# A change to a kernel

A Trainium2 kernel in Tile for eight cores. Each change is traced through the code before it is run; then its result is given, and at the end why.

## The inputs

From the reference program:

~~~python
kernel_name = 'mk_flamingo_gated_d2_seqx_r4_b24d50'
~~~

The reference program's inputs, by name, type and shape, before any split over the cores:

~~~text
x: bfloat16 [8, 112, 1024]
ctx_4096: bfloat16 [8, 375, 1024]
g_xattn: bfloat16 [2]
g_ffn: bfloat16 [2]
L0_xattn_Wq: bfloat16 [1024, 4096]
L0_xattn_Wk: bfloat16 [1024, 1024]
L0_xattn_Wv: bfloat16 [1024, 1024]
L0_xattn_Wo: bfloat16 [4096, 1024]
L0_xattn_q_norm_w: bfloat16 [128]
L0_xattn_k_norm_w: bfloat16 [128]
L0_ffn_weight: bfloat16 [1024, 1024]
L1_xattn_Wq: bfloat16 [1536, 1024]
L1_xattn_Wk: bfloat16 [384, 1024]
L1_xattn_Wv: bfloat16 [384, 1024]
L1_xattn_Wo: bfloat16 [1024, 1536]
L1_ffn_A: bfloat16 [8, 16, 1024]
L1_ffn_B: bfloat16 [8, 1024, 16]
L1_ffn_Wr: bfloat16 [8, 1024]
L1_ffn_br: bfloat16 [8]
~~~

## The kernel

This version passes the check below.

~~~python
import concourse.bass as bass
from concourse import mybir
from concourse.kernels.custom_comms.operand import get_peer_info
from concourse.libnrt import ArmIdentity
from concourse.masks import make_identity
AF = mybir.ActivationFunctionType
ALU = mybir.AluOpType
AX = mybir.AxisListType
BF = mybir.dt.bfloat16
F32 = mybir.dt.float32
L0 = 16
X0 = 128
NQ = 112
NC_ = 375
NKV = NQ + NC_
D = 1024
G0 = 8
HD1 = 96
def input_shard_spec():
    b = ("core_a", "core_b", "hbm")
    return {"x": (b, None, None), "ctx_4096": (b, None, None)}
def _bcast_rows(ap, parts, n, offset=0):
    return bass.AP(tensor=ap.tensor, offset=ap.offset + offset, ap=[[0, parts], [1, n]])
def kernel(tc, ins, outs):
    nc = tc.nc
    x = ins["x"][0]
    ctx = ins["ctx_4096"][0]
    out = outs[0]
    v, s, t, gp, sp = nc.vector, nc.scalar, nc.tensor, nc.gpsimd, nc.sync
    with tc.sbuf_pool(name="const", bufs=1) as cp, \
         tc.sbuf_pool(name="w", bufs=1) as wp, \
         tc.sbuf_pool(name="act", bufs=1) as ap_, \
         tc.sbuf_pool(name="ring", bufs=2) as rp, \
         tc.psum_pool(name="ps", bufs=1) as pp:
        def psum(tag, bufs, shape=(128, 512), dt=F32, name=None):
            return pp.tile(list(shape), dt, tag=tag, bufs=bufs, name=name or tag)
        sched = tc.manual_schedule(engines={mybir.EngineType.PE, mybir.EngineType.DVE, mybir.EngineType.SP, mybir.EngineType.Pool, mybir.EngineType.Activation})
        sched.__enter__()
        sync_dep = mybir.DependencyInfo(mybir.DependencyClass.Sync, mybir.DependencyReason.DATA)
        wq_hist = []
        def wload(out_, in_, lag=3):
            d = gp.dma_start(out=out_, in_=in_)
            if len(wq_hist) >= lag:
                tc.add_manual_dep(d.ins, wq_hist[-lag].ins.name, sync_dep, reason="bound the queued weight traffic")
            if not wq_hist:
                tc.add_manual_dep(d.ins, x_load.ins.name, sync_dep, reason="the context goes first")
            wq_hist.append(d)
        RB = 12
        def wtile(shape, name, dt=BF):
            return wp.tile(shape, dt, tag="w0", bufs=RB, name=name)
        xT = ap_.tile([128, 8, NQ], BF, name="xT")
        hT = ap_.tile([128, 8, 512], BF, name="hT")
        xin = ap_.tile([128, 4, D], BF, tag="kvB", name="xin")
        crows = [128, 128, NC_ - 256]
        sp.dma_start(out=xin[:, 0:2, :], in_=ctx[0:256, :].rearrange("(j p) d -> p j d", p=128))
        x_load = sp.dma_start(out=xin[0:NQ, 3, :], in_=x[:, :])
        ident = cp.tile([128, 128], BF, name="ident")
        make_identity(nc, ident[:])
        g4 = cp.tile([128, 4], BF, name="g4")
        s.dma_start(out=g4[:, 0:2], in_=_bcast_rows(ins["g_xattn"][:], 128, 2))
        s.dma_start(out=g4[:, 2:4], in_=_bcast_rows(ins["g_ffn"][:], 128, 2))
        qkw = cp.tile([128, 2], BF, name="qkw")
        brb = cp.tile([NQ, 8], BF, name="brb")
        wr = cp.tile([8, D], BF, name="wr")
        wk_src = ins["L0_xattn_Wk"].rearrange("(k p) n -> p k n", p=128)
        wk0 = []
        for c in range(2):
            w_ = wtile([128, 8, 512], "wk0")
            for e in range(2):
                if (c, e) == (0, 0):
                    sp.dma_start(out=w_[:, :, 0:256], in_=wk_src[:, :, 0:256])
                    sp.dma_start(out=xin[0:crows[2], 2, :], in_=ctx[256:NC_, :])
                else:
                    wload(w_[:, :, 256 * e:256 * e + 256], wk_src[:, :, 512 * c + 256 * e:512 * c + 256 * e + 256], lag=8)
            wk0.append(w_)
            if c == 0:
                gp.dma_start(out=qkw[:, 0:1], in_=ins["L0_xattn_q_norm_w"][:].rearrange("(p o) -> p o", o=1))
                gp.dma_start(out=qkw[:, 1:2], in_=ins["L0_xattn_k_norm_w"][:].rearrange("(p o) -> p o", o=1))
        wq_src = ins["L0_xattn_Wq"].rearrange("(k p) n -> p k n", p=128)
        wo_src = ins["L0_xattn_Wo"].rearrange("(c p) n -> p c n", p=128)
        wqs, wos = {}, {}
        def load_wq(g):
            wq = wqs[g] = wtile([128, 8, 512], "wq")
            for e in range(2):
                wload(wq[:, :, 256 * e:256 * e + 256], wq_src[:, :, 512 * g + 256 * e:512 * g + 256 * e + 256])
        def load_wo(g):
            wo = wos[g] = wtile([128, 4, D], "wo")
            for e in range(2):
                wload(wo[:, 2 * e:2 * e + 2, :], wo_src[:, 4 * g + 2 * e:4 * g + 2 * e + 2, :])
        load_wq(0)
        wv0 = []
        wv_src = ins["L0_xattn_Wv"].rearrange("(k p) n -> p k n", p=128)
        for c in range(2):
            w_ = wtile([128, 8, 512], "wv0")
            for e in range(2):
                wload(w_[:, :, 256 * e:256 * e + 256], wv_src[:, :, 512 * c + 256 * e:512 * c + 256 * e + 256])
            wv0.append(w_)
            if c == 0:
                load_wq(1)
                load_wo(0)
        ones_mean = cp.tile([128, 128], BF, name="ones_mean")
        v.memset(ones_mean[:], 1.0 / D)
        ones = cp.tile([128, 128], BF, name="ones")
        v.memset(ones[:], 1.0)
        eps = cp.tile([128, 3], F32, name="eps")
        v.memset(eps[:, 0:1], 1e-5)
        v.memset(eps[:, 1:2], 1e-6)
        v.memset(eps[:, 2:3], 128.0 * 1e-6)
        tg = cp.tile([128, 4], F32, name="tg")
        s.activation(out=tg[:], in_=g4[:], func=AF.Tanh)
        s.preload_act_table_set("natural_log_exp_and_others")
        tg16 = cp.tile([128, 1], F32, name="tg16")
        wqk = cp.tile([128, 1], F32, name="wqk")
        identf = cp.tile([128, 128], F32, name="identf")
        P = [cp.tile([NQ, 4, 512], BF, name=f"P{i}") for i in range(3)]
        for p_ in P:
            v.memset(p_[:, :, 0:L0], 0.0)
            v.memset(p_[:, :, L0 + NKV:512], 0.0)
        v.memset(hT[:, :, 0:L0], 0.0)
        h1 = ap_.tile([128, 8, 128], BF, name="h1")
        v.memset(h1[:, :, 0:L0], 0.0)
        class LayerNorm:
            def mean(self, src, tag):
                mp = psum(tag, 1, name="mp")
                for k in range(8):
                    t.matmul(mp[:, 0:NQ], ones_mean[:], src[:, k, :], start=k == 0, stop=k == 7)
                self.xc = rp.tile([128, 8, NQ], BF, tag="xc", bufs=1, name="xc")
                v.tensor_tensor(out=self.xc[:], in0=src[:], in1=mp[:, 0:NQ].unsqueeze(1).broadcast_to([128, 8, NQ]), op=ALU.subtract)
                self.sq = rp.tile([128, 8, NQ], BF, tag="sq", bufs=1, name="sq")
                s.activation(out=self.sq[:], in_=self.xc[:], func=AF.Square)
            def var(self, tag):
                vp = psum(tag, 1, name="vp")
                for k in range(8):
                    t.matmul(vp[:, 0:NQ], ones_mean[:], self.sq[:, k, :], start=k == 0, stop=k == 7)
                lnv = rp.tile([128, NQ], F32, tag="lnv", bufs=1, name="lnv")
                s.activation(out=lnv[:], in_=vp[:, 0:NQ], func=AF.Ln, bias=eps[:, 0:1])
                self.rstd = rp.tile([128, NQ], F32, tag="rstd", bufs=1, name="rstd")
                s.activation(out=self.rstd[:], in_=lnv[:], func=AF.Exp, scale=-0.5)
            def normed(self, dst):
                v.tensor_tensor(out=dst, in0=self.xc[:], in1=self.rstd[:].unsqueeze(1).broadcast_to([128, 8, NQ]), op=ALU.mult)
        filler = []
        def fill(ns):
            while filler and ns > 0:
                cost, fn = filler.pop(0)
                fn()
                ns -= cost
        KT = ap_.tile([128, 8, 512], BF, tag="kvA", name="KT")
        V0 = ap_.tile([128, 4, D], BF, tag="kvB", name="V0")
        kps, ksqs = {}, {}
        def k_ctx(h, lo=0, hi=NC_):
            if lo == 0:
                kps[h] = psum("sc", 3, name="kp") if h % 5 < 3 else psum("o", 2, name="kp")
            for k in range(8):
                t.matmul(kps[h][:, NQ + lo:NQ + hi], wk0[h // 4][:, k, 128 * (h % 4):128 * (h % 4) + 128], hT[:, k, X0 + lo:X0 + hi], start=k == 0, stop=k == 7)
        def k_lat(h):
            kp = kps[h]
            for k in range(8):
                t.matmul(kp[:, 0:NQ], wk0[h // 4][:, k, 128 * (h % 4):128 * (h % 4) + 128], hT[:, k, L0:X0], start=k == 0, stop=k == 7)
            ksq = ksqs[h] = rp.tile([128, NKV], BF, tag="ksq", name="ksq")
            s.activation(out=ksq[:], in_=kp[:, 0:NKV], func=AF.Square)
        def k_norm(h):
            kp = kps[h]
            ss = psum(("q", "av")[h % 2], 1, name="ss")
            t.matmul(ss[:, 0:NKV], ones[:], ksqs[h][:], start=True, stop=True)
            rk = rp.tile([128, NKV], F32, tag="rk", name="rk")
            s.activation(out=rk[:], in_=ss[:, 0:NKV], func=AF.Ln, scale=1.0 / 128.0, bias=eps[:, 1:2])
            s.activation(out=rk[:], in_=rk[:], func=AF.Exp, scale=-0.5)
            v.scalar_tensor_tensor(out=KT[:, h, 0:NKV], in0=kp[:, 0:NKV], scalar=wqk[:], in1=rk[:], op0=ALU.mult, op1=ALU.mult)
        def queue_proj(cost, mm, evac, tag="fl", bufs=1):
            box = []
            def step(k):
                if k == 0:
                    box.append(psum(tag, bufs, name="flp"))
                mm(box[0], k)
                if k == 7:
                    evac(box[0])
            for k in range(8):
                filler.append((cost, lambda k=k: step(k)))
        tok = lambda j: slice(128 * j, min(128 * j + 128, L0 + NKV))
        rows_of = lambda j: min(128, L0 + NKV - 128 * j)
        def q_v0(j, c, tag, bufs):
            rows = rows_of(j)
            def mm(p_, k):
                t.matmul(p_[0:rows, :], hT[:, k, tok(j)], wv0[c][:, k, :], start=k == 0, stop=k == 7)
            def evac(p_):
                if c == 0 and j < 2:
                    v.tensor_copy(out=V0[0:rows, j, 0:512], in_=p_[0:rows, :])
                else:
                    s.copy(out=V0[0:rows, j, 512 * c:512 * c + 512], in_=p_[0:rows, :])
            queue_proj(263, mm, evac, tag, bufs)
        QTs, rqs, PTs = {}, {}, {}
        qps, qsqs, smx, ATs = {}, {}, {}, {}
        def q_proj(g, half):
            wq = wqs[g]
            if half == 0:
                qps[g] = psum("q", 1, name="qp")
            qp = qps[g]
            for h in (2 * half, 2 * half + 1):
                for k in range(8):
                    t.matmul(qp[:, NQ * h:NQ * h + NQ], wq[:, k, 128 * h:128 * h + 128], hT[:, k, L0:X0], start=k == 0, stop=k == 7)
            if half == 1:
                qsq = qsqs[g] = rp.tile([128, 4 * NQ], BF, tag="qsq", name="qsq")
                s.activation(out=qsq[:], in_=qp[:, 0:4 * NQ], func=AF.Square)
                QT = QTs[g] = rp.tile([128, 4 * NQ], BF, tag="QT", name="QT")
                v.tensor_copy(out=QT[:], in_=qp[:, 0:4 * NQ])
        def q_norm(g):
            qsq = qsqs[g]
            qn = psum("av", 1, name="qn")
            for h in range(4):
                t.matmul(qn[0:NQ, h:h + 1], qsq[:, NQ * h:NQ * h + NQ], ones[:, 0:1], start=True, stop=True)
            lnq = rp.tile([NQ, 4], F32, tag="lnq", name="lnq")
            s.activation(out=lnq[:], in_=qn[0:NQ, 0:4], func=AF.Ln, bias=eps[0:NQ, 2:3])
            rq = rqs[g] = rp.tile([NQ, 4], F32, tag="rq", name="rq")
            s.activation(out=rq[:], in_=lnq[:], func=AF.Exp, scale=-0.5)
        def sm_tiles(key):
            smx[key] = [rp.tile([NQ, 4], F32, tag=n, name=n) for n in ("mx", "nb", "sm", "ri")]
        keys = slice(L0, L0 + NKV)
        def score0(g, h):
            if h == 0:
                sm_tiles(g)
            mx, nb, sm, ri = smx[g]
            Pt, sca = P[g % 3], rqs[g][:, h:h + 1]
            sc = psum("sc", 3, name="sc")
            t.matmul(sc[0:NQ, 0:NKV], QTs[g][:, NQ * h:NQ * h + NQ], KT[:, g, 0:NKV], start=True, stop=True)
            v.tensor_reduce(out=mx[:, h:h + 1], in_=sc[0:NQ, 0:NKV], op=ALU.max, axis=AX.X)
            v.tensor_scalar(out=nb[:, h:h + 1], in0=mx[:, h:h + 1], scalar1=sca, scalar2=-1.0, op0=ALU.mult, op1=ALU.mult)
            s.activation(out=Pt[:, h, keys], in_=sc[0:NQ, 0:NKV], func=AF.Exp, bias=nb[:, h:h + 1], scale=sca, accum_out=sm[:, h:h + 1])
        def norm0(g, h):
            _, _, sm, ri = smx[g]
            Pt = P[g % 3]
            v.reciprocal(out=ri[:, h:h + 1], in_=sm[:, h:h + 1])
            v.tensor_scalar(out=Pt[:, h, keys], in0=Pt[:, h, keys], scalar1=ri[:, h:h + 1], scalar2=None, op0=ALU.mult)
            if h == 3:
                PT = PTs[g] = rp.tile([128, 16, NQ], BF, tag="PT", bufs=2, name="PT")
                sp.dma_start_transpose(out=PT[:], in_=Pt[:].rearrange("p h c -> p (h c)"))
        def attend(g):
            PTv = PTs[g][:].rearrange("p (h j) q -> p j h q", j=4)
            av = psum("av", 1, name="av")
            for j in range(4):
                rows = rows_of(j)
                t.matmul(av[:, 0:4 * NQ].rearrange("p (h q) -> p h q", h=4), V0[0:rows, j, 128 * g:128 * g + 128], PTv[0:rows, j], start=j == 0, stop=j == 3)
            AT = ATs[g] = rp.tile([128, 4 * NQ], BF, tag="AT", name="AT")
            s.copy(out=AT[:], in_=av[:, 0:4 * NQ])
        def o_mm(g, h, n):
            o_ = (oA, oB)[n // 4]
            t.matmul(o_[:, NQ * (n % 4):NQ * (n % 4) + NQ], wos[g][:, h, 128 * n:128 * n + 128], ATs[g][:, NQ * h:NQ * h + NQ],
                     start=(g == 0 and h == 0 and n % 4 == 0), stop=(g == G0 - 1 and h == 3), skip_group_check=True)
        def o_proj(g, half):
            for h in (2 * half, 2 * half + 1):
                for n in range(8):
                    o_mm(g, h, n)
        LAG = 2
        wk1 = wp.tile([128, 8, 384], BF, name="wk1")
        wv1 = wp.tile([128, 8, 384], BF, name="wv1")
        load_wo(1)
        for w_, nm in ((wk1, "Wk"), (wv1, "Wv")):
            d = sp.dma_start_transpose(out=w_[:], in_=ins["L1_xattn_" + nm][:, :])
            tc.add_manual_dep(d.ins, wq_hist[-3].ins.name, sync_dep, reason="the first layer's weights go first")
        for g in range(2, G0):
            load_wq(g)
            load_wo(g)
        wf = []
        wf_src = ins["L0_ffn_weight"].rearrange("(k p) n -> p k n", p=128)
        for c in range(2):
            w_ = wtile([128, 8, 512], "wf")
            for e in range(2):
                wload(w_[:, :, 256 * e:256 * e + 256], wf_src[:, :, 512 * c + 256 * e:512 * c + 256 * e + 256])
            wf.append(w_)
        gp.dma_start(out=brb[:], in_=_bcast_rows(ins["L1_ffn_br"][:], NQ, 8))
        gp.dma_start(out=wr[:], in_=ins["L1_ffn_Wr"][:, :])
        wq1 = []
        def load_q1():
            c = len(wq1)
            wq1.append(wtile([128, 8, 384], "wq1"))
            sp.dma_start_transpose(out=wq1[c][:], in_=ins["L1_xattn_Wq"][384 * c:384 * c + 384, :])
        KT1 = ap_.tile([HD1, 4, NKV], BF, name="KT1")
        V1 = ap_.tile([128, 4, 384], BF, name="V1")
        def q_k1(h, tag="fl", bufs=1):
            def mm(p_, k):
                t.matmul(p_[0:HD1, 0:NC_], wk1[:, k, HD1 * h:HD1 * h + HD1], hT[:, k, X0:L0 + NKV], start=k == 0, stop=k == 7)
            def evac(p_):
                s.copy(out=KT1[:, h, NQ:NKV], in_=p_[0:HD1, 0:NC_])
            queue_proj(193, mm, evac, tag, bufs)
        def q_v1(j, tag="fl", bufs=1):
            rows = rows_of(j)
            def mm(p_, k):
                t.matmul(p_[0:rows, 0:384], hT[:, k, tok(j)], wv1[:, k, :], start=k == 0, stop=k == 7)
            def evac(p_):
                s.copy(out=V1[0:rows, j, :], in_=p_[0:rows, 0:384])
            queue_proj(198, mm, evac, tag, bufs)
        for j in range(4):
            q_v0(j, 0, *(("fl", 1) if j in (0, 3) else ("o", 2)))
        for j in range(4):
            q_v0(j, 1, *(("fl", 1) if j else ("o", 2)))
        def turn_in(j, rows, dst, tag):
            tp = psum(tag, 1, shape=(128, 8, 128), dt=BF, name="tin")
            for k in range(8):
                t.transpose(tp[:, k, 0:rows], xin[0:rows, j, 128 * k:128 * k + 128], ident[0:rows, 0:rows])
            v.tensor_copy(out=dst, in_=tp[:, :, 0:rows])
        ln0 = LayerNorm()
        place = lambda j: hT[:, :, X0 + 128 * j:X0 + 128 * j + crows[j]]
        turn_in(0, 128, place(0), "fl")
        turn_in(1, 128, place(1), "av")
        turn_in(3, NQ, xT[:], "fl")
        ln0.mean(xT, "q")
        k_ctx(0, 0, 256)
        turn_in(2, crows[2], place(2), "av")
        k_ctx(1, 0, 256)
        k_ctx(0, 256)
        ln0.var("q")
        ln0.normed(hT[:, :, L0:X0])
        k_ctx(1, 256)
        k_ctx(2)
        k_ctx(3)
        v.tensor_tensor(out=wqk[:], in0=qkw[:, 0:1], in1=qkw[:, 1:2], op=ALU.mult)
        v.tensor_scalar(out=tg16[:], in0=tg[:, 3:4], scalar1=16.0, scalar2=None, op0=ALU.mult)
        for h in range(8):
            k_lat(h)
            if h > 0:
                k_norm(h - 1)
            if 0 < h < 5:
                k_ctx(h + 3)
            if h > 4:
                fill(800)
        v.tensor_copy(out=identf[:], in_=ident[:])
        k_norm(7)
        q_proj(0, 0)
        q_proj(0, 1)
        fill(1050)
        q_norm(0)
        budget = {0: (1050, 1050, 1050), 1: (1050, 1050, 1050), 6: (772, 772, 0), 7: (0, 772, 0)}
        for g in range(G0):
            if g == 6:
                q_k1(0)
                q_k1(1)
                q_k1(2, "sc", 3)
                q_k1(3, "sc", 3)
                for j in range(1, 4):
                    q_v1(j, "sc", 3)
            score0(g, 0)
            if g == G0 - 1:
                fill(772)
                attend(g - LAG)
            score0(g, 1)
            norm0(g, 0)
            fill(budget.get(g, (1050, 1050, 0))[0])
            if g < G0 - 1:
                q_proj(g + 1, 0)
            if LAG <= g < G0 - 1:
                attend(g - LAG)
            score0(g, 2)
            norm0(g, 1)
            if g < G0 - 1:
                q_proj(g + 1, 1)
            fill(budget.get(g, (1050, 1050, 0))[1])
            score0(g, 3)
            norm0(g, 2)
            if g == LAG:
                oA = psum("o", 2, name="oA")
                oB = psum("o", 2, name="oB")
            if g >= LAG:
                o_proj(g - LAG, 0)
            fill(budget.get(g, (0, 0, 0))[2])
            if g < G0 - 1:
                q_norm(g + 1)
            norm0(g, 3)
            if g >= LAG:
                o_proj(g - LAG, 1)
        attend(G0 - 2)
        fill(8 * 193)
        o_proj(G0 - 2, 0)
        o_proj(G0 - 2, 1)
        attend(G0 - 1)
        fill(8 * 193)
        for p in range(2):
            for h in range(4):
                for n in range(4 * p, 4 * p + 4):
                    o_mm(G0 - 1, h, n)
        wa = wp.tile([128, 8, 144], BF, name="wa")
        sp.dma_start_transpose(out=wa[:, :, 0:128], in_=ins["L1_ffn_A"].rearrange("h r d -> (h r) d"))
        for _ in range(4):
            load_q1()
        wo1 = []
        for c in range(3):
            w_ = wtile([128, 4, D], "wo1")
            sp.dma_start_transpose(out=w_[:], in_=ins["L1_xattn_Wo"][:, 512 * c:512 * c + 512])
            wo1.append(w_)
        bl = wp.tile([128, 8, 8, 16], BF, name="bl")
        for c in range(8):
            gp.dma_start(out=bl[:, c], in_=ins["L1_ffn_B"][:, 128 * c:128 * c + 128, :].rearrange("h o r -> o h r"))
        x1b = ap_.tile([128, 8, NQ], BF, name="x1b")
        x1f = ap_.tile([128, 8, NQ], F32, name="x1f")
        x2b = ap_.tile([128, 8, NQ], BF, name="x2b")
        x2f = ap_.tile([128, 8, NQ], F32, name="x2f")
        halves = lambda a, b: [(p_[:, 0:4 * NQ].rearrange("p (n q) -> p n q", n=4), slice(4 * i, 4 * i + 4)) for i, p_ in enumerate((a, b))]
        for pv, sl in halves(oA, oB):
            v.scalar_tensor_tensor(out=x1b[:, sl, :], in0=pv, scalar=tg[:, 0:1], in1=xT[:, sl, :], op0=ALU.mult, op1=ALU.add)
        fill(700)
        l1 = LayerNorm()
        l1.mean(x1b, "q")
        for pv, sl in halves(oA, oB):
            v.scalar_tensor_tensor(out=x1f[:, sl, :], in0=pv, scalar=tg[:, 0:1], in1=xT[:, sl, :], op0=ALU.mult, op1=ALU.add)
        fill(1400)
        wrp = psum("av", 1, shape=(128, 8, 8), dt=BF, name="wrp")
        for k in range(8):
            t.transpose(wrp[:, k, :], wr[:, 128 * k:128 * k + 128], ident[0:8, 0:8])
        v.tensor_copy(out=wa[:, :, 128:136], in_=wrp[:])
        wb = wp.tile([128, D], BF, name="wb")
        wbp = psum("fl", 1, shape=(128, 1024), dt=BF, name="wbp")
        for c in range(8):
            t.transpose(wbp[:, 128 * c:128 * c + 128], bl[:, c].rearrange("p h r -> p (h r)"), ident[:])
        fA = psum("o", 2, name="fA")
        fB = psum("o", 2, name="fB")
        def ffn0(n):
            f_ = (fA, fB)[n // 4]
            for k in range(8):
                t.matmul(f_[:, NQ * (n % 4):NQ * (n % 4) + NQ], wf[n // 4][:, k, 128 * (n % 4):128 * (n % 4) + 128], l1.xc[:, k, :], start=k == 0, stop=k == 7)
        ffn0(0)
        ffn0(1)
        ffn0(2)
        l1.var("q")
        rs = rp.tile([128, NQ], F32, name="rs")
        v.tensor_scalar(out=rs[:], in0=l1.rstd[:], scalar1=tg[:, 2:3], scalar2=None, op0=ALU.mult)
        s.copy(out=wb[:], in_=wbp[:])
        csp = psum("av", 1, name="csp")
        for k in range(8):
            t.matmul(csp[:, 0:136], ones_mean[:], wa[:, k, 0:136], start=k == 0, stop=k == 7)
        wac = wp.tile([128, 8, 136], BF, name="wac")
        v.tensor_tensor(out=wac[:], in0=wa[:, :, 0:136], in1=csp[:, 0:136].unsqueeze(1).broadcast_to([128, 8, 136]), op=ALU.subtract)
        for n in range(3, 8):
            ffn0(n)
        for pv, sl in halves(fA, fB):
            v.tensor_tensor(out=x2f[:, sl, :], in0=pv, in1=rs[:].unsqueeze(1).broadcast_to([128, 4, NQ]), op=ALU.mult)
            v.tensor_tensor(out=x2b[:, sl, :], in0=x2f[:, sl, :], in1=x1f[:, sl, :], op=ALU.add)
            gp.tensor_tensor(out=x2f[:, sl, :], in0=x2f[:, sl, :], in1=x1f[:, sl, :], op=ALU.add)
        fill(900)
        l2 = LayerNorm()
        l2.mean(x2b, "q")
        fill(10000)
        q1ps = {}
        def q1_proj(g, hs):
            if hs[0] == 0:
                q1ps[g] = psum(("fl", "q")[g % 2], 1, name="qp1")
            qp = q1ps[g]
            for h in hs:
                for k in range(8):
                    t.matmul(qp[0:HD1, NQ * h:NQ * h + NQ], wq1[g][:, k, HD1 * h:HD1 * h + HD1], l2.xc[:, k, :], start=k == 0, stop=k == 7)
        def q1_scale(g):
            QT = QTs[8 + g] = rp.tile([128, 4 * NQ], BF, tag="QT", name="QT1")
            v.tensor_tensor(out=QT[0:HD1, :].rearrange("p (h q) -> p h q", h=4), in0=q1ps[g][0:HD1, 0:4 * NQ].rearrange("p (h q) -> p h q", h=4),
                            in1=rs1[0:HD1, :].unsqueeze(1).broadcast_to([HD1, 4, NQ]), op=ALU.mult)
        k1ps = {}
        def k1_lat(h):
            kp = k1ps[h] = psum("av", 1, name="kp1l")
            for k in range(8):
                t.matmul(kp[0:HD1, 0:NQ], wk1[:, k, HD1 * h:HD1 * h + HD1], l2.xc[:, k, :], start=k == 0, stop=k == 7)
        def k1_scale(h):
            v.tensor_tensor(out=KT1[:, h, 0:NQ], in0=k1ps[h][0:HD1, 0:NQ], in1=l2.rstd[0:HD1, :], op=ALU.mult)
        def gated_inverse(g):
            ri = smx[8 + g][3]
            v.reciprocal(out=ri[:], in_=smx[8 + g][2][:])
            v.tensor_scalar(out=ri[:], in0=ri[:], scalar1=tg[0:NQ, 1:2], scalar2=None, op0=ALU.mult)
        def score1(g, h):
            if h == 0:
                sm_tiles(8 + g)
                PTs[8 + g] = rp.tile([128, 16, NQ], BF, tag="PT", bufs=2, name="PT1")
            mx, nb, sm, ri = smx[8 + g]
            Pt = P[g % 3]
            i = 4 * g + h
            sc = psum("sc", 3, name="sc1") if g == 3 or i % 5 < 3 else psum("o", 2, name="sc1")
            t.matmul(sc[0:NQ, 0:NKV], QTs[8 + g][0:HD1, NQ * h:NQ * h + NQ], KT1[:, g, :], start=True, stop=True)
            v.tensor_reduce(out=nb[:, h:h + 1], in_=sc[0:NQ, 0:NKV], op=ALU.max, axis=AX.X, negate=True)
            s.activation(out=Pt[:, h, keys], in_=sc[0:NQ, 0:NKV], func=AF.Exp, bias=nb[:, h:h + 1], accum_out=sm[:, h:h + 1])
            if h == 1 and g > 0:
                gated_inverse(g - 1)
            if h % 2 == 1:
                sp.dma_start_transpose(out=PTs[8 + g][:, 4 * h - 4:4 * h + 4, :], in_=Pt[:, h - 1:h + 1, :].rearrange("p h c -> p (h c)"))
        A1 = ap_.tile([128, 12, NQ], BF, name="A1")
        ats, avs = {}, {}
        def attend1(g, hs=(0, 1, 2, 3)):
            PT = PTs[8 + g]
            if hs[0] == 0:
                avs[g] = psum("av", 1, name="av1")
            av = avs[g]
            for h in hs:
                for j in range(4):
                    rows = rows_of(j)
                    t.matmul(av[0:NQ, HD1 * h:HD1 * h + HD1], PT[0:rows, 4 * h + j, :], V1[0:rows, j, HD1 * g:HD1 * g + HD1], start=j == 0, stop=j == 3)
            if hs[-1] == 3:
                ri, sm = smx[8 + g][3], smx[8 + g][2]
                if g == 3:
                    gated_inverse(g)
                at = ats[g] = rp.tile([NQ, 384], BF, tag="at", name="at")
                v.tensor_tensor(out=at[:].rearrange("p (h d) -> p h d", h=4), in0=av[0:NQ, 0:384].rearrange("p (h d) -> p h d", h=4),
                                in1=ri[:].unsqueeze(2).broadcast_to([NQ, 4, HD1]), op=ALU.mult)
        def turn1(g):
            tp = psum(("fl", "q")[g % 2], 1, shape=(128, 3, NQ), dt=BF, name="atp")
            for c in range(3):
                t.transpose(tp[:, c, :], ats[g][:, 128 * c:128 * c + 128], ident[0:NQ, 0:NQ])
            s.copy(out=A1[:, 3 * g:3 * g + 3, :], in_=tp[:])
        ops = []
        def rows2(c):
            ops.append(psum("o", 2, name="o1"))
            for k in range(4):
                t.matmul(ops[c][0:NQ, 128 * k:128 * k + 128], x2f[:, 4 * c + k, :], identf[:], start=k == 0, stop=False, skip_group_check=True)
        rs1 = rp.tile([128, NQ], F32, name="rs1")
        k1_lat(0)
        q1_proj(0, (0, 1))
        l2.var("q")
        v.tensor_scalar(out=rs1[:], in0=l2.rstd[:], scalar1=float(HD1) ** -0.5, scalar2=None, op0=ALU.mult)
        k1_scale(0)
        q1_proj(0, (2, 3))
        q1_scale(0)
        k1_lat(1)
        k1_scale(1)
        q1_proj(1, (0, 1))
        score1(0, 0)
        q1_proj(1, (2,))
        score1(0, 1)
        q1_proj(1, (3,))
        score1(0, 2)
        q1_scale(1)
        k1_lat(2)
        k1_scale(2)
        score1(0, 3)
        q1_proj(2, (0,))
        score1(1, 0)
        q1_proj(2, (1,))
        score1(1, 1)
        l2.normed(h1[:, :, L0:X0])
        q1_proj(2, (2,))
        score1(1, 2)
        q1_proj(2, (3,))
        q1_scale(2)
        k1_lat(3)
        k1_scale(3)
        score1(1, 3)
        q1_proj(3, (0,))
        score1(2, 0)
        q1_proj(3, (1,))
        score1(2, 1)
        q1_proj(3, (2, 3))
        q1_scale(3)
        vp = psum("av", 1, name="vp1l")
        for k in range(8):
            t.matmul(vp[:, 0:384], h1[:, k, :], wv1[:, k, :], start=k == 0, stop=k == 7)
        s.copy(out=V1[:, 0, :], in_=vp[:, 0:384])
        score1(2, 2)
        rows2(0)
        score1(2, 3)
        attend1(0)
        score1(3, 0)
        rows2(1)
        score1(3, 1)
        turn1(0)
        attend1(1)
        score1(3, 2)
        score1(3, 3)
        turn1(1)
        def o1(c, ks):
            for k in ks:
                t.matmul(ops[c][0:NQ, :], A1[:, k, :], wo1[k // 4][:, k % 4, 512 * c:512 * c + 512], start=False, stop=k == 11, skip_group_check=True)
        o1(0, range(3))
        o1(1, range(3))
        attend1(2)
        o1(0, range(3, 6))
        o1(1, range(3, 6))
        turn1(2)
        attend1(3, (0, 1))
        o1(0, range(6, 9))
        attend1(3, (2, 3))
        o1(1, range(6, 9))
        turn1(3)
        for c in range(2):
            o1(c, range(9, 12))
        x3b = wtile([NQ, D], "x3b")
        x3T = wtile([128, 8, NQ], "x3T")
        st = rp.tile([NQ, 2, 6], F32, name="st")
        tbs = [psum("sc", 3, shape=(128, 4, NQ), dt=BF, name="tb") for _ in range(2)]
        for c in range(2):
            s.copy(out=x3b[:, 512 * c:512 * c + 512], in_=ops[c][0:NQ, :])
        v.bn_stats(out=st[:, 0, :], in_=x3b[:, 0:512])
        for c in range(2):
            for k in range(4):
                t.transpose(tbs[c][:, k, :], x3b[:, 512 * c + 128 * k:512 * c + 128 * k + 128], ident[0:NQ, 0:NQ])
            (v.tensor_copy if c == 0 else s.copy)(out=x3T[:, 4 * c:4 * c + 4, :], in_=tbs[c][:])
        v.bn_stats(out=st[:, 1, :], in_=x3b[:, 512:1024])
        lo = psum("av", 1, name="lo")
        for k in range(8):
            t.matmul(lo[0:NQ, 0:136], x3T[:, k, :], wac[:, k, :], start=k == 0, stop=k == 7)
        mv = rp.tile([NQ, 2], F32, name="mv")
        v.bn_aggr(out=mv[:], in_=st[:])
        l3 = rp.tile([NQ, 1], F32, name="l3")
        s.activation(out=l3[:], in_=mv[:, 1:2], func=AF.Ln, bias=eps[0:NQ, 0:1])
        r3 = rp.tile([NQ, 1], F32, name="r3")
        s.activation(out=r3[:], in_=l3[:], func=AF.Exp, scale=-0.5)
        lg = rp.tile([NQ, 8], F32, name="lg")
        v.scalar_tensor_tensor(out=lg[:], in0=lo[0:NQ, 128:136], scalar=r3[:], in1=brb[:], op0=ALU.mult, op1=ALU.add)
        lm = rp.tile([NQ, 1], F32, name="lm")
        v.tensor_reduce(out=lm[:], in_=lg[:], op=ALU.max, axis=AX.X, negate=True)
        le = rp.tile([NQ, 8], F32, name="le")
        ls = rp.tile([NQ, 1], F32, name="ls")
        s.activation(out=le[:], in_=lg[:], func=AF.Exp, bias=lm[:], accum_out=ls[:])
        r16 = rp.tile([NQ, 1], F32, name="r16")
        v.tensor_tensor(out=r16[:], in0=r3[:], in1=tg16[0:NQ, :], op=ALU.mult)
        li = rp.tile([NQ, 1], F32, name="li")
        v.reciprocal(out=li[:], in_=ls[:])
        v.tensor_scalar(out=le[:], in0=le[:], scalar1=li[:], scalar2=r16[:], op0=ALU.mult, op1=ALU.mult)
        lw = rp.tile([NQ, 8, 16], BF, name="lw")
        v.tensor_tensor(out=lw[:], in0=lo[0:NQ, 0:128].rearrange("p (h r) -> p h r", h=8), in1=le[:].unsqueeze(2).broadcast_to([NQ, 8, 16]), op=ALU.mult)
        lt = psum("fl", 1, shape=(128, NQ), dt=BF, name="lt")
        t.transpose(lt[:], lw[:].rearrange("p h r -> p (h r)"), ident[0:NQ, 0:NQ])
        lT = rp.tile([128, NQ], BF, name="lT")
        v.tensor_copy(out=lT[:], in_=lt[:])
        res = [wtile([NQ, 512], f"res{c}") for c in range(2)]
        every = [ap_.tile([NQ, 8, 512], BF, tag=("kvA", "kvB")[c], name=f"every{c}") for c in range(2)]
        for c in range(2):
            t.matmul(ops[c][0:NQ, :], lT[:], wb[:, 512 * c:512 * c + 512], start=False, stop=True, skip_group_check=True)
            (s.copy, v.tensor_copy)[c](out=res[c][:], in_=ops[c][0:NQ, :])
        sched.__exit__(None, None, None)
        with tc.collective(replica_groups=[list(range(8))], shared_outs=[e[:] for e in every], sems=2) as cc:
            for arm in tc.SwitchCoreId([mybir.EngineType.Pool, mybir.EngineType.SP, mybir.EngineType.Activation], n=128):
                r = arm.logical % 8
                chip = {a.logical % 8: a.pa for k in range(8) for a in [ArmIdentity(int(arm) // 8 * 8 + k, n=128)]}
                if r == 0:
                    arrivals = sum(get_peer_info(chip[i], arm.pa).peer_dma_mask.bit_count() for i in range(1, 8))
                    cc.wait_entry_barrier(synchronizes=[])
                    for c in range(2):
                        sp.dma_start(out=out[0, :, 512 * c:512 * c + 512], in_=res[c][:])
                    for c in range(2):
                        cc.wait_inc(cc.sems[c], arrivals, acquire=[every[c][:]])
                    for c in range(2):
                        sl = slice(512 * c, 512 * c + 512)
                        for i in (1, 4):
                            n = slice(i, min(i + 4, 8) if i == 4 else 4)
                            (sp, s)[c].dma_start(out=out[n, :, sl].rearrange("r p f -> p r f"), in_=every[c][:, n, :])
                else:
                    peer = get_peer_info(arm.pa, chip[0])
                    for c in range(2):
                        cc.remote_dma(every[c][:, r, :], res[c][:], remote_sem=cc.sems[c], pid=peer.peer_pid,
                                      routing_id=peer.peer_routing_id, dma_engine_mask=peer.peer_dma_mask)
~~~

## The check

Each version is built for the chip and then run in the instruction-level simulator with its race detector on. The run must end, and the outputs must be finite and agree with the reference within bounds. A version can fail by a data race, a semaphore race, a deadlock, NaN or inf, wrong values, a read of memory that it has not written, or a refusal by the build. The simulator fills memory that was never written with NaN and refuses most reads of bytes that still belong to an earlier tile. Tile gives a tile its slot at its first write; tiles of one tag take their slots in the order in which the code first writes them, while other ready work may be reordered; a deadlock over slots is found when the kernel is built.

## Change 1, to the kernel above

~~~diff
--- before.py
+++ after.py
@@ -120,14 +120,14 @@
         h1 = ap_.tile([128, 8, 128], BF, name="h1")
         v.memset(h1[:, :, 0:L0], 0.0)
         class LayerNorm:
-            def mean(self, src, tag):
+            def mean(self, src, tag, xc=None, sq=None):
                 mp = psum(tag, 1, name="mp")
                 for k in range(8):
                     t.matmul(mp[:, 0:NQ], ones_mean[:], src[:, k, :], start=k == 0, stop=k == 7)
-                self.xc = rp.tile([128, 8, NQ], BF, tag="xc", bufs=1, name="xc")
-                v.tensor_tensor(out=self.xc[:], in0=src[:], in1=mp[:, 0:NQ].unsqueeze(1).broadcast_to([128, 8, NQ]), op=ALU.subtract)
-                self.sq = rp.tile([128, 8, NQ], BF, tag="sq", bufs=1, name="sq")
-                s.activation(out=self.sq[:], in_=self.xc[:], func=AF.Square)
+                self.xc = xc if xc is not None else rp.tile([128, 8, NQ], BF, tag="xc", bufs=1, name="xc")[:]
+                v.tensor_tensor(out=self.xc, in0=src[:], in1=mp[:, 0:NQ].unsqueeze(1).broadcast_to([128, 8, NQ]), op=ALU.subtract)
+                self.sq = sq if sq is not None else rp.tile([128, 8, NQ], BF, tag="sq", bufs=1, name="sq")[:]
+                s.activation(out=self.sq, in_=self.xc, func=AF.Square)
             def var(self, tag):
                 vp = psum(tag, 1, name="vp")
                 for k in range(8):
@@ -137,7 +137,7 @@
                 self.rstd = rp.tile([128, NQ], F32, tag="rstd", bufs=1, name="rstd")
                 s.activation(out=self.rstd[:], in_=lnv[:], func=AF.Exp, scale=-0.5)
             def normed(self, dst):
-                v.tensor_tensor(out=dst, in0=self.xc[:], in1=self.rstd[:].unsqueeze(1).broadcast_to([128, 8, NQ]), op=ALU.mult)
+                v.tensor_tensor(out=dst, in0=self.xc, in1=self.rstd[:].unsqueeze(1).broadcast_to([128, 8, NQ]), op=ALU.mult)
         filler = []
         def fill(ns):
             while filler and ns > 0:
@@ -275,11 +275,19 @@
             sp.dma_start_transpose(out=wq1[c][:], in_=ins["L1_xattn_Wq"][384 * c:384 * c + 384, :])
         KT1 = ap_.tile([HD1, 4, NKV], BF, name="KT1")
         V1 = ap_.tile([128, 4, 384], BF, name="V1")
-        def q_k1(h, tag="fl", bufs=1):
+        def q_k1(c, tag="fl", bufs=1):
             def mm(p_, k):
-                t.matmul(p_[0:HD1, 0:NC_], wk1[:, k, HD1 * h:HD1 * h + HD1], hT[:, k, X0:L0 + NKV], start=k == 0, stop=k == 7)
+                t.matmul(p_[:, 0:NC_], wk1[:, k, 128 * c:128 * c + 128], hT[:, k, X0:L0 + NKV], start=k == 0, stop=k == 7)
             def evac(p_):
-                s.copy(out=KT1[:, h, NQ:NKV], in_=p_[0:HD1, 0:NC_])
+                i = 0
+                while i < 4:
+                    n = 4 * c + i
+                    h, to = divmod(n, 3)
+                    size = 1
+                    while i + size < 4 and to + size < 3 and (i, to) in ((0, 0), (2, 0)) and size < (4, 2)[i // 2]:
+                        size += 1
+                    s.copy(out=KT1[32 * to:32 * to + 32 * size, h, NQ:NKV], in_=p_[32 * i:32 * i + 32 * size, 0:NC_])
+                    i += size
             queue_proj(193, mm, evac, tag, bufs)
         def q_v1(j, tag="fl", bufs=1):
             rows = rows_of(j)
@@ -302,14 +310,14 @@
         turn_in(0, 128, place(0), "fl")
         turn_in(1, 128, place(1), "av")
         turn_in(3, NQ, xT[:], "fl")
+        k_ctx(0, 0, 256)
         ln0.mean(xT, "q")
-        k_ctx(0, 0, 256)
         turn_in(2, crows[2], place(2), "av")
         k_ctx(1, 0, 256)
         k_ctx(0, 256)
+        k_ctx(1, 256)
         ln0.var("q")
         ln0.normed(hT[:, :, L0:X0])
-        k_ctx(1, 256)
         k_ctx(2)
         k_ctx(3)
         v.tensor_tensor(out=wqk[:], in0=qkw[:, 0:1], in1=qkw[:, 1:2], op=ALU.mult)
@@ -334,7 +342,6 @@
                 q_k1(0)
                 q_k1(1)
                 q_k1(2, "sc", 3)
-                q_k1(3, "sc", 3)
                 for j in range(1, 4):
                     q_v1(j, "sc", 3)
             score0(g, 0)
@@ -371,7 +378,7 @@
         o_proj(G0 - 2, 0)
         o_proj(G0 - 2, 1)
         attend(G0 - 1)
-        fill(8 * 193)
+        fill(6 * 198)
         for p in range(2):
             for h in range(4):
                 for n in range(4 * p, 4 * p + 4):
@@ -406,9 +413,6 @@
             t.transpose(wrp[:, k, :], wr[:, 128 * k:128 * k + 128], ident[0:8, 0:8])
         v.tensor_copy(out=wa[:, :, 128:136], in_=wrp[:])
         wb = wp.tile([128, D], BF, name="wb")
-        wbp = psum("fl", 1, shape=(128, 1024), dt=BF, name="wbp")
-        for c in range(8):
-            t.transpose(wbp[:, 128 * c:128 * c + 128], bl[:, c].rearrange("p h r -> p (h r)"), ident[:])
         fA = psum("o", 2, name="fA")
         fB = psum("o", 2, name="fB")
         def ffn0(n):
@@ -421,12 +425,6 @@
         l1.var("q")
         rs = rp.tile([128, NQ], F32, name="rs")
         v.tensor_scalar(out=rs[:], in0=l1.rstd[:], scalar1=tg[:, 2:3], scalar2=None, op0=ALU.mult)
-        s.copy(out=wb[:], in_=wbp[:])
-        csp = psum("av", 1, name="csp")
-        for k in range(8):
-            t.matmul(csp[:, 0:136], ones_mean[:], wa[:, k, 0:136], start=k == 0, stop=k == 7)
-        wac = wp.tile([128, 8, 136], BF, name="wac")
-        v.tensor_tensor(out=wac[:], in0=wa[:, :, 0:136], in1=csp[:, 0:136].unsqueeze(1).broadcast_to([128, 8, 136]), op=ALU.subtract)
         for n in range(3, 8):
             ffn0(n)
         for pv, sl in halves(fA, fB):
@@ -434,9 +432,20 @@
             v.tensor_tensor(out=x2b[:, sl, :], in0=x2f[:, sl, :], in1=x1f[:, sl, :], op=ALU.add)
             gp.tensor_tensor(out=x2f[:, sl, :], in0=x2f[:, sl, :], in1=x1f[:, sl, :], op=ALU.add)
         fill(900)
+        wbp = psum("fl", 1, shape=(128, 1024), dt=BF, name="wbp")
+        for c in range(8):
+            t.transpose(wbp[:, 128 * c:128 * c + 128], bl[:, c].rearrange("p h r -> p (h r)"), ident[:])
+        sq2 = wtile([128, 8, 128], "sq2")
+        gp.memset(sq2[:, :, 0:L0], 0.0)
         l2 = LayerNorm()
-        l2.mean(x2b, "q")
+        l2.mean(x2b, "q", h1[:, :, L0:X0], sq2[:, :, L0:X0])
+        csp = psum("av", 1, name="csp")
+        for k in range(8):
+            t.matmul(csp[:, 0:136], ones_mean[:], wa[:, k, 0:136], start=k == 0, stop=k == 7)
+        s.copy(out=wb[:], in_=wbp[:])
         fill(10000)
+        wac = wp.tile([128, 8, 136], BF, name="wac")
+        v.tensor_tensor(out=wac[:], in0=wa[:, :, 0:136], in1=csp[:, 0:136].unsqueeze(1).broadcast_to([128, 8, 136]), op=ALU.subtract)
         q1ps = {}
         def q1_proj(g, hs):
             if hs[0] == 0:
@@ -507,6 +516,12 @@
         k1_lat(0)
         q1_proj(0, (0, 1))
         l2.var("q")
+        vc = psum("o", 2, name="vc")
+        for k in range(8):
+            t.matmul(vc[:, 0:1], sq2[:, k, :], ones_mean[:, 0:1], start=k == 0, stop=k == 7)
+        rv = rp.tile([128, 1], F32, name="rv")
+        s.activation(out=rv[:], in_=vc[:, 0:1], func=AF.Ln, bias=eps[:, 0:1])
+        s.activation(out=rv[:], in_=rv[:], func=AF.Exp, scale=-0.5)
         v.tensor_scalar(out=rs1[:], in0=l2.rstd[:], scalar1=float(HD1) ** -0.5, scalar2=None, op0=ALU.mult)
         k1_scale(0)
         q1_proj(0, (2, 3))
@@ -527,7 +542,6 @@
         score1(1, 0)
         q1_proj(2, (1,))
         score1(1, 1)
-        l2.normed(h1[:, :, L0:X0])
         q1_proj(2, (2,))
         score1(1, 2)
         q1_proj(2, (3,))
@@ -544,7 +558,7 @@
         vp = psum("av", 1, name="vp1l")
         for k in range(8):
             t.matmul(vp[:, 0:384], h1[:, k, :], wv1[:, k, :], start=k == 0, stop=k == 7)
-        s.copy(out=V1[:, 0, :], in_=vp[:, 0:384])
+        s.activation(out=V1[:, 0, :], in_=vp[:, 0:384], func=AF.Copy, scale=rv[:])
         score1(2, 2)
         rows2(0)
         score1(2, 3)
@@ -605,9 +619,9 @@
         v.tensor_tensor(out=r16[:], in0=r3[:], in1=tg16[0:NQ, :], op=ALU.mult)
         li = rp.tile([NQ, 1], F32, name="li")
         v.reciprocal(out=li[:], in_=ls[:])
-        v.tensor_scalar(out=le[:], in0=le[:], scalar1=li[:], scalar2=r16[:], op0=ALU.mult, op1=ALU.mult)
+        v.tensor_tensor(out=r16[:], in0=r16[:], in1=li[:], op=ALU.mult)
         lw = rp.tile([NQ, 8, 16], BF, name="lw")
-        v.tensor_tensor(out=lw[:], in0=lo[0:NQ, 0:128].rearrange("p (h r) -> p h r", h=8), in1=le[:].unsqueeze(2).broadcast_to([NQ, 8, 16]), op=ALU.mult)
+        v.scalar_tensor_tensor(out=lw[:], in0=lo[0:NQ, 0:128].rearrange("p (h r) -> p h r", h=8), scalar=r16[:], in1=le[:].unsqueeze(2).broadcast_to([NQ, 8, 16]), op0=ALU.mult, op1=ALU.mult)
         lt = psum("fl", 1, shape=(128, NQ), dt=BF, name="lt")
         t.transpose(lt[:], lw[:].rearrange("p h r -> p (h r)"), ident[0:NQ, 0:NQ])
         lT = rp.tile([128, NQ], BF, name="lT")
~~~

### Trace

1. Hunks in order.
- `LayerNorm.mean` gains `xc`/`sq` destinations; `self.xc`, `self.sq` become access patterns; `normed` follows.
- `q_k1` takes a 128-column chunk `c` and splits the result over KT1.
- `k_ctx(0, 0, 256)` moves ahead of `ln0.mean`; `k_ctx(1, 256)` ahead of `ln0.var`.
- `q_k1(3)` goes; one fill becomes `fill(6 * 198)`.
- `wbp` (fl), `csp` (av), `wb` and `wac` move later.
- New `sq2` (tag w0); l2 writes h1 and sq2 directly.
- New `vc` (tag o), `rv` (ring). `l2.normed` goes; V1 block 0 is scaled by `rv`.
- The softmax inverse folds into `r16`, then into `lw`.

2. `LayerNorm`. Are remaining uses still valid? ln0 and l1 keep the tag "xc" tile with `[:]` applied; `ffn0` uses `l1.xc[:, k, :]`, and `var` uses `self.sq[:, k, :]`; slicing a 3-D pattern gives [128, 112]. For l2, `h1[:, :, L0:X0]` is [128, 8, 112], the shape of `src[:]` and of the broadcast. The subtract has one PSUM input, which is legal.

3. `q_k1`. Does every KT1 byte get the right head? wk1 column 128c+32i is 32n with n = 4c+i, and head h = n//3 owns columns 96h on, so 32n = 96h + 32·to.
- c=0: i=0, n=0 grows to size 3 (to+3<3 fails): KT1[0:96, 0] from p_[0:96]. i=3, n=3: KT1[0:32, 1] from p_[96:128].
- c=1: n=4 KT1[32:64, 1] from p_[0:32]; n=5 KT1[64:96, 1] from p_[32:64]; i=2, n=6, (2,0), limit 2: KT1[0:64, 2] from p_[64:128].
- c=2: n=8 KT1[64:96, 2] from p_[0:32]; n=9..11 go singly to KT1[0:32], [32:64], [64:96] of head 3 from p_[32:64], [64:96], [96:128].

All twelve blocks are written once. Is a ScalarE copy between quadrants legal? All starts are multiples of 32, and no span from 32 or 96 exceeds 32 partitions, none from 64 exceeds 64. The Trainium skill does not state a ScalarE rule that input and output share a start quadrant; its Vector page keeps start quadrants of input and output as separate state. A small doubt about the builder remains.

4. Do the fills still finish the work? The V0 queue has 64 steps: 12 in the `h > 4` fills, 4 before `q_norm(0)`, 12 each at g=0 and 1, 8 each at g=2, 3, 4. That is 64. At g=6, 48 steps are queued: 24 of 193, 24 of 198. g=6 runs 4+4; g=7 runs 4+4; `fill(8 * 193)` runs 8, ending `q_k1(2)` at 24. `fill(6 * 198)` runs 6 (1188 reaches 0). `fill(700)` runs 4 (34), `fill(1400)` 8 (42), `fill(900)` 5 (47). The last step, k=7 of `q_v1(3)`, falls in `fill(10000)`. All evacuations precede `score1` in code, so V1 blocks 1 to 3 and KT1 context columns are written.

5. Open accumulations interrupted by other PE work: `q_v1(1)` pauses at k=5 while `o_mm` runs. The clearing of written-bits covers one bank; q_v1 sits in sc, `o_mm` in o, `csp` in av. No sc tile is otherwise written before `score1`. No clearing reaches it.

6. Moved `k_ctx`. `k_ctx(0, 0, 256)` reads hT columns 128..383, written by `turn_in(0)` and `turn_in(1)` before. `k_ctx(1, 256)` reads columns from `turn_in(2)`, placed before it. Its `start` clears bits in kps[1]'s bank, but columns 112..367 already hold finished sums, whose data stays. `ln0.mean` and `var` use q, untouched.

7. fl and av. `wbp` takes fl after `q_k1(1)` was evacuated; the remaining fill uses sc. It is read by `s.copy(out=wb[:]...)` before `q1_proj(0)` writes fl. ScalarE order is Square, then that copy; Square waits on VectorE's subtract, which waits on mean's matmuls in q, issued after the transposes. No cycle. `csp` takes av after `wrp` was copied; VectorE's `wac` line precedes `k1_scale(0)`, so `k1_lat(0)` can get av. `csp` reads wa 0:136, columns 0:128 from the DMA and 128:136 from `wrp`.

8. sq2's slot. First-write order in w0: wk0 0-1, wq/wv/wo through 19, wf 20-21, wq1 22-25, wo1 26-28, sq2 29, x3b 30, x3T 31, res 32-33. With 12 slots taken in turn (an assumption), sq2 would need tile 17 (wo of g=6), last read by `o_proj(G0 - 2, 1)`, earlier on PE; x3b and x3T would need 18 and 19 (g=7), and res wf. Whichever tiles they follow, tiles 0 to 21 are all read earlier. The Pool memset waits only on finished PE work.

9. Is sq2 fully written before `vc`? Columns 0:16 come from `gp.memset(sq2[:, :, 0:L0], 0.0)`, columns 16:128 from Square. `vc` uses lhsT [128,128], rhs [128,1], giving 128 rows: sum of squares over 1024. Rows 0..15 are 0, and Ln of 0+1e-5 is finite. Both operands are bf16.

10. The o tag: fA, fB, then vc, then score1 i=3, 4, 8, 9, then ops. vc needs fA, read by the x2f lines on VectorE before l2.mean; it is freed by rv's Ln on ScalarE, ahead of score1's Exps. No loop.

11. V1 block 0. Without `normed`, h1 holds centred values, columns 0:16 zero from the early memset. `vp` has tokens on partitions; multiplying row q by `rv` equals normalising before the product. `rv` is [128, 1] fp32; the Trainium skill's ScalarE page allows per-partition scale pointers and counts copy among every set's fillers. `q1_scale` and `k1_scale` applied rstd already, so h1 serves them unnormalised, as xc did.

12. Tail. Formerly lw = lo·(le·li·r16). Now r16 = r3·tg16·li, and lw = (lo·r16)·le: equal up to rounding. One PSUM tensor input, SBUF scalar; `li` is written just before.

13. Space, bytes per partition, 32-byte rounding: w 119168, act 48832, const 15840, ring 28288 before; sum 212128. rv adds 2·32: 212192, against about 212,800 (about 208 KiB). It fits by about 600; sq2 lives inside the w0 slots.

14. Weighing: nothing traced leads to a race, stale read or slot cycle. The riskiest new access is `vc` reading all 128 columns of sq2, closed by the Pool memset of columns 0:16. Residual doubt lies in the quadrant-shifting ScalarE copies and the tight space. The forecast is a pass.

Verdict before the run: it passes the check (chance of passing: 86 in 100).

### Result

The version passed the check.

## Why change 1 passed

A near version deadlocked:

~~~text
concourse.bass_interp.DeadlockException: Deadlock detected!
Tile kp1l_1797 (needed by I-1798, InstMatmult from kernel.py::464) is waiting for a slot of tag 'av' of pool 'ps' (bufs=1); all of that tag's slots are held by csp_1782.
If the tiles on a line above must be live at the same time, raise bufs= for their tag or give some of them another tag.
Core 0, ins I-1799, InstMatmult from kernel.py::464 deadlocked waiting for instruction I-1798, InstMatmult from kernel.py::464 to start in instruction I-1799
Core 0, ins I-1800, InstMatmult from kernel.py::464 deadlocked waiting for instruction I-1799, InstMatmult from kernel.py::464 to start in instruction I-1800
[cut]
~~~

From that version to this one:

~~~diff
--- before.py
+++ after.py
@@ -446,4 +446,5 @@
         fill(10000)
         wac = wp.tile([128, 8, 136], BF, name="wac")
+        v.tensor_tensor(out=wac[:], in0=wa[:, :, 0:136], in1=csp[:, 0:136].unsqueeze(1).broadcast_to([128, 8, 136]), op=ALU.subtract)
         q1ps = {}
         def q1_proj(g, hs):
@@ -542,5 +543,4 @@
         q1_proj(2, (1,))
         score1(1, 1)
-        v.tensor_tensor(out=wac[:], in0=wa[:, :, 0:136], in1=csp[:, 0:136].unsqueeze(1).broadcast_to([128, 8, 136]), op=ALU.subtract)
         q1_proj(2, (2,))
         score1(1, 2)
~~~

The weakest place is tag `av`, which has one slot (`bufs=1`). Here `csp` takes that slot, and `k1_lat(0)` asks for it next for `kp1l`. `csp` gives the slot up only when its reader, the `v.tensor_tensor(out=wac[:], ...)` subtract, has run. In the passing version that line stands directly after `wac = wp.tile(...)`. It is therefore ahead of `k1_scale(0)` in VectorE's order, which `manual_schedule` fixes as written. It waits only for `csp` and `wa`, both issued earlier.

The near version has the same subtract after `score1(1, 1)`. There VectorE reaches `k1_scale(0)` first. That line needs `kp1l`, whose matmuls need the slot, which `csp` holds until a subtract queued behind `k1_scale(0)`.

The message names the two tiles: `kp1l_1797`, needed by I-1798, waits while "all of that tag's slots are held by csp_1782". The message does not print the head, but it is the `k1_lat(0)` tile: tiles of one tag are first written in code order, and that is the first `av` tile after `csp`. The rule comes from the message and the code: a single slot's last reader must not stand, on an in-order engine, behind work that needs the next tile of that tag. The build found this cycle, so no program reached a chip.

The trace in hindsight. Step 7 decided it: "VectorE's `wac` line precedes `k1_scale(0)`, so `k1_lat(0)` can get av" is the very order whose loss deadlocked the near version. Recounts agree: 64 V0 steps; 48 later steps with the last one left for `fill(10000)`; twelve KT1 blocks; 212192 of about 212,800 bytes, about 600 spare.

The pass settles, for the build and simulator, step 3's doubt over ScalarE copies between quadrants and step 13's tight space. Whether the chip takes those copies as meant is not run. Step 8 assumes "slots taken in turn"; the pass shows no cycle there but does not print the slots.

To carry over. When the evacuation of a single-slot PSUM tile is moved later, check that its reader still comes, in that engine's order, before the first instruction that depends on the next tile of the same tag.
